# A change to a kernel

A Trainium2 kernel in raw Bass. Each change is traced through the code before it is run; then its result is given, and at the end why.

## The inputs

From the reference program:

~~~python
kernel_name = 'mk_adaln_attn_ffn_d2_seqx_r8_8de148'
~~~

The reference program's inputs, by name, type and shape:

~~~text
x: float32 [16, 128, 128]
cond_1024: float32 [16, 128]
L0_attn_key: float32 [256, 2, 128]
L0_attn_value: float32 [256, 2, 128]
L0_attn_in_proj_weight: float32 [384, 128]
L0_attn_out_weight: float32 [128, 128]
L0_cond2_weight_matrix: float32 [256, 128]
L0_cond2_W_proj: float32 [128, 128]
L0_cond2_b_proj: float32 [128]
L0_ffn_W_fc: float32 [512, 128]
L0_ffn_b_fc: float32 [512]
L0_ffn_A_fc: float32 [16, 128]
L0_ffn_B_fc: float32 [512, 16]
L0_ffn_W_proj: float32 [128, 512]
L0_ffn_b_proj: float32 [128]
L0_ffn_A_proj: float32 [16, 512]
L0_ffn_B_proj: float32 [128, 16]
L1_cond_Wx: float32 [128, 128]
L1_cond_Wh: float32 [128, 128]
L1_cond_b: float32 [128]
L1_attn_w_a: float32 [128, 128]
L1_attn_w_x: float32 [128, 128]
L1_attn_w_out: float32 [128, 64]
L1_attn_mat_v_real: float32 [64, 64]
L1_attn_mat_v_imag: float32 [64, 64]
L1_attn_last_hidden_real: float32 [64]
L1_attn_last_hidden_imag: float32 [64]
L1_cond2_Wxz: float32 [128, 128]
L1_cond2_bxz: float32 [128]
L1_cond2_Whz: float32 [128, 128]
L1_cond2_bhz: float32 [128]
L1_cond2_Wxr: float32 [128, 128]
L1_cond2_bxr: float32 [128]
L1_cond2_Whr: float32 [128, 128]
L1_cond2_bhr: float32 [128]
L1_cond2_Wxh: float32 [128, 128]
L1_cond2_bxh: float32 [128]
L1_cond2_Whh: float32 [128, 128]
L1_cond2_bhh: float32 [128]
L1_cond2_Whq: float32 [128, 128]
L1_cond2_bhq: float32 [128]
L1_ffn_Win: float32 [128, 64]
L1_ffn_bin_: float32 [64]
L1_ffn_W1: float32 [64, 16]
L1_ffn_b1: float32 [64, 16]
L1_ffn_W2: float32 [64, 16]
L1_ffn_b2: float32 [64]
L1_ffn_Wout: float32 [64, 128]
L1_ffn_bout: float32 [128]
~~~

## The kernel

This version passes the check below. Parts that the changes do not touch are left out, as marked.

~~~python
from contextlib import ExitStack
import numpy as np
import concourse.bass as bass
import concourse.mybir as mybir
F32 = mybir.dt.float32
F16 = mybir.dt.float16
BF16 = mybir.dt.bfloat16
I32 = mybir.dt.int32
ACT = mybir.ActivationFunctionType
ALU = mybir.AluOpType
AX = mybir.AxisListType
B, T, D = 16, 128, 128
TOK = B * T
NH, HD = 16, 8
F = 512
FB = F // 128
R = 16
NI = 64
NK = 8
CT = 8
CH = CT * B
NCH = T // CT
TILE = 512
NT = TOK // TILE
HB = B // 2
NEWTON_FIRST = 2
NEWTON_PER_CHUNK = 2
NEWTON_SCALED = 20
NEWTONS = 28
NEWTON_SCALE = 1.9
GROUPS = ((0, 128), (128, 384), (512, 512), (1024, 512), (1536, 512))
GROUP_AT = {0: 2, 3: 3, 6: 4}
RSQRT_MAGIC = float(0x5f3759df)
RSQRT_STEPS = 3
QMAX = 127.0
ROUND = 12582912.0
def bc(ap, axis, n):
    v = ap.unsqueeze(axis)
    return v.to_broadcast(list(v.shape[:axis]) + [n] + list(v.shape[axis + 1:]))
def build(nc, d, out):
    with ExitStack() as ctx:
        def sb(name, shape, dt=F32):
            return ctx.enter_context(nc.sbuf_tensor(name, shape, dt))
        def sem(name):
            return ctx.enter_context(nc.semaphore(name))
        psum = ctx.enter_context(nc.psum_tensor("psum", [128, 8, 512], F32))
        bank = [psum[:, i, :] for i in range(8)]
        v_dram = [nc.dram_tensor("v_dram" + str(i), (128, 128), F32, kind="Internal").ap() for i in range(2)]
# ... lines 49 to 52 left out
        ident = sb("ident", [128, 128])
# ... lines 54 to 58 left out
        w_ff = sb("w_ff", [128, 2, F])
# ... lines 60 to 91 left out
        kv = sb("kv", [128, 2, 2, CH])
        v_c = sb("v_c", [128, 2, CT, 16])
# ... lines 94 to 98 left out
        prec = sb("prec", [128, NH])
        pt_par = sb("pt_par", [128, 2, 2, CH])
        attn = sb("attn", [128, NH, HD])
        attn_t = sb("attn_t", [128, CH])
        xx = sb("xx", [128, 2, 128])
        dd = sb("dd", [128, 128])
        two_i = sb("two_i", [128, 2, 128])
        exp_warm = sb("exp_warm", [128, 1])
        fro = sb("fro", [128, 4])
        wabs = sb("wabs", [128, 2, F])
        wq = sb("wq", [128, 2, F])
        wq2 = sb("wq2", [128, 2, F])
        wmax = sb("wmax", [128, 2])
# ... lines 112 to 119 left out
        u_pr = sb("u_pr", [128, B])
# ... lines 121 to 156 left out
        add = sb("add", [128, B, 2])
# ... lines 158 to 168 left out
        ld_c, ld_w, ld_u, ld_att, ld_ff, ld_v, ld_rec, ld_l1 = (
            sem(n) for n in ("ld_c", "ld_w", "ld_u", "ld_att", "ld_ff", "ld_v", "ld_rec", "ld_l1"))
        ld_x = [sem("ld_x" + str(g)) for g in range(len(GROUPS))]
        zeros_set, q_setup, h0_set, s_div = (sem(n) for n in ("zeros_set", "q_setup", "h0_set", "s_div"))
        (c_prod, c_sum, c_max, c_sub, c_exp, c_tot, c_rec, c_wts) = (
            sem(n) for n in ("c_prod", "c_sum", "c_max", "c_sub", "c_exp", "c_tot", "c_rec", "c_wts"))
        (w_abs, w_max, w_row, w_top, w_diag, w_spread, w_scale, w_quot, w_err, w_lora, w_effs) = (sem(n) for n in (
            "w_abs", "w_max", "w_row", "w_top", "w_diag", "w_spread", "w_scale", "w_quot", "w_err", "w_lora", "w_effs"))
        (u_1, u_g, u_2, u_w, n_sq, n_fro, n_neg, n_sum, n_rec, n_x0) = (sem(n) for n in (
            "u_1", "u_g", "u_2", "u_w", "n_sq", "n_fro", "n_neg", "n_sum", "n_rec", "n_x0"))
        (s_qin, s_qkv, s_kv, s_qpar, s_kbd, s_v, s_vd, s_vc, s_vbd, s_sc, s_pmax, s_psub, s_exp, s_psum, s_prec,
         s_pt, s_ptb, s_pv, s_att, s_attt, s_attc, s_o, s_res) = (sem(n) for n in (
             "s_qin", "s_qkv", "s_kv", "s_qpar", "s_kbd", "s_v", "s_vd", "s_vc", "s_vbd", "s_sc", "s_pmax",
             "s_psub", "s_exp", "s_psum", "s_prec", "s_pt", "s_ptb", "s_pv", "s_att", "s_attt", "s_attc", "s_o",
             "s_res"))
        (n_t, n_d, n_x, n_ev) = (sem(n) for n in ("n_t", "n_d", "n_x", "n_ev"))
        (f_lg, f_lgc, f_fc, f_ge, f_pr, f_x) = (sem(n) for n in ("f_lg", "f_lgc", "f_fc", "f_ge", "f_pr", "f_x"))
        (split_w, split_b, split_c, r_mm, r_h16, r_h, r_low) = (
            sem(n) for n in ("split_w", "split_b", "split_c", "r_mm", "r_h16", "r_h", "r_low"))
# ... lines 188 to 190 left out
             "u_mm", "u_cp", "s_init", "s_m", "s_red", "s_s", "y_mm", "x_cp", "x_1", "v_inv", "v_out"))
        (g_rmm, g_zmm, g_cmm, g_rs, g_zs, g_oz, g_hs, g_rh16, g_rh, g_rlo, g_zhs, g_h16, g_h, g_hlo) = (
            sem(n) for n in ("g_rmm", "g_zmm", "g_cmm", "g_rs", "g_zs", "g_oz", "g_hs", "g_rh16", "g_rh", "g_rlo",
                             "g_zhs", "g_h16", "g_h", "g_hlo"))
        (y_pe, y_cp, i_mm, i_cp, q_re, q_mm, q_x, w2_set, o_mm, g_mm, g_cp, stored) = (sem(n) for n in (
            "y_pe", "y_cp", "i_mm", "i_cp", "q_re", "q_mm", "q_x", "w2_set", "o_mm", "g_mm", "g_cp", "stored"))
        block = ctx.enter_context(nc.Block())
        @block.sync
        def _(sp):
            def load_x(g):
                first, n = GROUPS[g]
                at = slice(first, first + n)
                sp.dma_start(x_all[:, at], d["x"][:, at]).then_inc(ld_x[g], 16)
            load_x(0)
            for dst, src in ((w_qkv[:, :, :], "w_qkv"), (kmask[:, :], "kmask"), (w_o[:, :], "w_o"),
                             (vmask[:, :], "vmask")):
                sp.dma_start(dst, d[src]).then_inc(ld_att, 16)
            load_x(1)
            for dst, src in ((c2_w[:, :, :], "c2_w"), (c2_b[:, :], "c2_b")):
                sp.dma_start(dst, d[src]).then_inc(ld_u, 16)
            load_x(2)
            load_x(3)
            load_x(4)
            sp.dma_start(w_ff[:, :, :], d["w_ff"]).then_inc(ld_w, 16)
            for dst, src in ((a_ff[:, :], "a_ff"), (b_ff[:, :], "b_ff"), (bias_ff[:, :], "bias_ff")):
                sp.dma_start(dst, d[src]).then_inc(ld_ff, 16)
            sp.dma_start(w_rec[:, :, :], d["w_rec"]).then_inc(ld_rec, 16)
            for dst, src in ((w_rnn[:, :], "w_rnn"), (w_ax[:, :, :], "w_ax"),
                             (w_out2[:, :], "w_out2"), (v_ri[:, :, :], "v_ri"), (h0_ri[:, :], "h0_ri"),
                             (w_gx[:, :, :], "w_gx"), (b_gx[:, :, :], "b_gx"), (b_rnn[:, :], "b_rnn"), (w_q[:, :], "w_q"),
                             (b_q[:, :], "b_q"), (w_in[:, :], "w_in"), (b_in[:, :], "b_in"), (w1[:, :], "w1"),
                             (b1[:, :], "b1"), (w2[:, :], "w2"), (b2[:, :], "b2"), (w_y[:, :], "w_y"),
                             (b_y[:, :], "b_y")):
                sp.dma_start(dst, d[src]).then_inc(ld_l1, 16)
            for c in range(NCH):
                par = c % 2
                sp.wait_ge(s_v, c + 1)
                if c >= 2:
                    sp.wait_ge(s_vc, 128 * (c - 1))
                sp.dma_start(v_dram[par], kv[:, par, 1, :]).then_inc(s_vd, 16)
                sp.wait_ge(s_vd, 16 * (c + 1))
                if c >= 2:
                    sp.wait_ge(s_vbd, c - 1)
                for e in range(8):
                    sp.dma_start(v_c[16 * e:16 * e + 16, par, :, :],
                                 v_dram[par][:, 16 * e:16 * e + 16].rearrange("(o k) x -> k o x", o=CT)).then_inc(s_vc, 16)
            with sp.Fori(0, NCH // 2) as p:
                sp.wait_ge(q_x, 2 * p + 2)
                sp.dma_start(out[:, bass.ds(p * 2 * CH, 2 * CH)],
                             x_all[:, bass.ds(p * 2 * CH, 2 * CH)]).then_inc(stored, 16)
            sp.wait_ge(stored, 16 * (NCH // 2))
        W_LOADS, U_LOADS, ATT_LOADS, FF_LOADS, V_LOADS, L1_LOADS = 16 * 1, 16 * 2, 16 * 5, 16 * 3, 16 * 2, 16 * 18
        @block.gpsimd
        def _(pool):
# ... lines 245 to 265 left out
            def split_biases(step):
# ... lines 267 to 269 left out
                elif step == 1:
                    pool.tensor_tensor(b_r1[:, :, :], b_gx[:, :, :], b_s[:, 0, :, :], ALU.subtract).then_inc(split_b, 1)
                elif step == 2:
                    pool.tensor_copy(b_s[:, 1, :, :], b_r1[:, :, :]).then_inc(split_b, 1)
                else:
                    pool.tensor_tensor(b_s[:, 2, :, :], b_r1[:, :, :], b_s[:, 1, :, :], ALU.subtract).then_inc(split_b, 1)
                pool.wait_ge(split_b, step + 2)
            def k_heads(c, par):
                pool.wait_ge(s_kv, c + 1)
                if not (isinstance(c, int) and c < 2):
                    pool.wait_ge(s_sc, c - 1)
                pool.tensor_tensor(kbd[:, par, :, :, :],
                                   bc(kv[:, par, 0, :].rearrange("p (o s) -> p o s", o=CT), 2, 8),
                                   bc(bc(kmask[:, :], 1, CT), 3, 16), ALU.mult).then_inc(s_kbd, 1)
                pool.wait_ge(s_kbd, c + 1)
            def v_heads(c, par):
                pool.wait_ge(s_vc, 128 * (c + 1))
                if c >= 2:
                    pool.wait_ge(s_pv, c - 1)
                pool.tensor_tensor(vbd[:, par, :, :, :], bc(v_c[:, par, :, :].rearrange("p o (h e) -> p (o h) e", h=2), 2, 8),
                                   bc(bc(vmask[:, :], 1, 2 * CT), 3, 8), ALU.mult).then_inc(s_vbd, 1)
                pool.wait_ge(s_vbd, c + 1)
            def attention(c, par, front, back, ahead, ahead2):
                if ahead:
# ... lines 294 to 301 left out
                    split_biases(c - 8)
            pool.wait_ge(ld_att, ATT_LOADS)
            k_heads(0, 0)
            run_attention(pool, attention)
        ZEROS = 8
        def cond_psum(g):
            return bank[5 if g >= 2 else g][:, 0:GROUPS[g][1]]
        def fc_psum(t, k):
            return bank[(1, 0, 2, 3)[k]] if t == 0 else bank[2 + k % 2]
        def proj_psum(t):
            return bank[6] if 0 < t < NT - 1 else bank[7]
        FFN_AT = ({1: (2, 3), 2: (4, 5), 3: (6, 7)}, {5: (0,), 6: (1,)})
        RELU_AT = ({0: (6,), 1: (7,)}, {4: (0,), 5: (1, 2), 6: (3, 4), 7: (5,)})
        def gate(w, par):
            return bank[2 * par + w % 2][:, CH * (w // 2):CH * (w // 2) + CH]
        @block.tensor
        def _(pe):
            pe.wait_ge(zeros_set, 1)
            def cond_sum(g):
                first, n = GROUPS[g]
                pe.wait_ge(c_prod, g + 1)
                pe.matmul(cond_psum(g), ones[:, :], prod[:, first:first + n], start=True, stop=True).then_inc(c_sum, 1)
            def element_logits(step):
                if step == 0:
                    pe.wait_ge(ld_u, U_LOADS)
                    pe.wait_ge(c_sub, 1)
                    pe.matmul(bank[0][:, 0:B], c2_w[:, 0, :], cond[:, :], start=True, stop=True).then_inc(u_1, 1)
                else:
                    pe.wait_ge(u_g, 1)
                    pe.matmul(bank[0][:, B:2 * B], c2_w[:, 1, :], u_c2[:, :], start=True, stop=True).then_inc(u_2, 1)
            def weight_max(step):
                if step == 0:
                    pe.wait_ge(w_max, 1)
                    pe.matmul(bank[0][0:2, 0:128], wmax[:, :], ident[:, :], start=True, stop=True).then_inc(w_row, 1)
                else:
                    pe.wait_ge(w_diag, 1)
                    pe.matmul(bank[0][:, 128:130], ones[0:2, :], wdiag[:, :], start=True, stop=True).then_inc(w_spread, 1)
            pe.wait_ge(ld_c, 16)
            cond_sum(0)
            pe.wait_ge(n_fro, 1)
            pe.matmul(bank[7][:, 0:1], ones[:, :], fro[:, 0:1], start=True, stop=True).then_inc(n_sum, 1)
            def low_rank(part):
                pe.wait_ge(ld_ff, FF_LOADS)
                if part == 0:
                    pe.wait_ge(w_scale, 1)
                    pe.matmul(bank[0][:, :], a_ff[:, 0:128], b_ff[:, 0:F], start=True, stop=True).then_inc(w_lora, 1)
                else:
                    for k in range(FB):
                        mm = pe.matmul(bank[1][:, 128 * k:128 * k + 128], a_ff[:, 128 + 128 * k:256 + 128 * k],
                                       b_ff[:, F:F + 128], start=True, stop=True)
                    mm.then_inc(w_lora, 1)
            def newton_t(n):
                if n >= NEWTONS:
                    return
                if n == 0:
                    pe.wait_ge(n_x0, 1)
                else:
                    pe.wait_ge(n_ev, n)
                pe.matmul(bank[7][:, 0:128], a_t[:, :], xx[:, 0, :], start=True, stop=True).then_inc(n_t, 1)
            def newton_x(n):
                if n >= NEWTONS:
                    return
                pe.wait_ge(n_d, n + 1)
                pe.matmul(bank[7][:, 128:256], xx[:, 1, :], dd[:, :], start=True, stop=True)
                pe.matmul(bank[7][:, 256:384], dd[:, :], xx[:, 1, :], start=True, stop=True).then_inc(n_x, 1)
            def qkv(c, par):
                pe.wait_ge(s_qin, c + 1)
                if not (isinstance(c, int) and c == 0):
                    pe.wait_ge(s_qpar, 2 * c)
                for i in range(2):
                    pe.matmul(bank[4][:, 128 * i:128 * i + 128], w_qkv[:, i, :], qin[:, par, :], start=True, stop=True)
                pe.matmul(bank[4][:, 256:384], qin[:, par, :], w_qkv[:, 2, :], start=True, stop=True).then_inc(s_qkv, 1)
            def ff_logits(t):
                pe.wait_ge(s_res, NCH // NT * (t + 1))
                if t == 0:
                    pe.wait_ge(w_effs, 1)
                else:
                    pe.wait_ge(f_lgc, t)
# ... lines 380 to 382 left out
            def attn_o(b):
                pe.wait_ge(s_attc, b + 1)
                pe.matmul(bank[6][:, 256:384], w_o[:, :], attn_t[:, :], start=True, stop=True).then_inc(s_o, 1)
            def attention(c, par, front, back, ahead, ahead2):
                n, odd, b = NEWTON_FIRST + NEWTON_PER_CHUNK * c, 1 - par, c - 1
                if front:
                    pe.wait_ge(s_kbd, c + 1)
                    pe.wait_ge(s_qpar, 2 * c + 2)
                if back:
                    if c - 1 in GROUP_AT:
                        pe.wait_ge(c_sub, GROUP_AT[c - 1] + 1)
                    pe.wait_ge(s_exp, c)
                    for h in range(2):
                        mm = pe.transpose(bank[5][:, 128 * h:128 * h + 128], probs[:, 8 * h:8 * h + 8, :], ident[:, :])
                    mm.then_inc(s_pt, 1)
                if front:
                    for g in range(4):
                        for h in range(2):
                            for o in range(2):
                                mm = pe.matmul(psum[32 * g:32 * g + 32, 2 + h, 0:128],
                                               q_par[64 * h:64 * h + 64, par, o, 32 * g:32 * g + 32],
                                               kbd[64 * h:64 * h + 64, par, 2 * g + o, :, :],
                                               start=(o == 0), stop=(o == 1))
                    mm.then_inc(s_sc, 1)
                if not (isinstance(c, int) and c < 2):
                    attn_o(c - 2)
                newton_x(n - 1)
                if ahead:
                    qkv(c + 1, odd)
                if c in (6, 7):
                    weight_max(c - 6)
                if c == 0:
                    element_logits(1)
                if c in (NCH - 4, NCH - 3):
                    low_rank(c - NCH + 4)
                if c == NCH - 2:
                    ff_logits(0)
                if c == NCH - 1:
                    ff_fc(0, 0)
                if not front:
# ... lines 423 to 426 left out
                if back:
                    pe.wait_ge(s_ptb, 2 * c)
                    pe.wait_ge(s_vbd, c)
                if c >= 2:
                    pe.wait_ge(s_res, c - 1)
# ... lines 432 to 436 left out
                                               pt_par[:, o, h, 32 * g:32 * g + 32],
                                               vbd[:, odd, 2 * (2 * g + o) + h, :, :],
                                               start=(o == 0), stop=(o == 1))
                    mm.then_inc(s_pv, 1)
                if not front:
                    ff_fc(0, 3)
                if c in GROUP_AT:
                    cond_sum(GROUP_AT[c])
                if front:
                    newton_t(n + 1)
                if c == NCH - 1:
                    ff_fc(0, 1)
                if back:
                    pe.wait_ge(s_att, c)
                    pe.transpose(bank[6][:, 128:256], attn[:, :, :], ident[:, :]).then_inc(s_attt, 1)
                if not front:
                    ff_proj(0, 0)
                    ff_proj(0, 1)
                    attn_o(c - 1)
            def ff_fc(t, k):
                pe.wait_ge(f_lgc, t + 1)
                if t == 0:
                    if k == 0:
                        pe.wait_ge(w_effs, 2)
                    if k == 2:
                        pe.wait_ge(s_psub, NCH)
                else:
                    pe.wait_ge(f_ge, FB * t + k - 1)
                pe.matmul(fc_psum(t, k)[:, :], w_eff[:, 0, 128 * k:128 * k + 128], logits[:, t % 2, :],
                          start=True, stop=True).then_inc(f_fc, 1)
# ... lines 467 to 510 left out
            def bias(ps, w, first):
                for part in range(3):
                    pe.matmul(ps, b_s[:, part, w, :], ones_b[:, :], start=(first and part == 0), stop=False,
                              skip_group_check=True)
            def rnn_in(k, par):
                pe.matmul(bank[5][:, CH * par:CH * par + CH], w_rnn[:, :], x_all[:, bass.ds(k * CH, CH)],
                          start=True, stop=False, skip_group_check=True)
            def gate_x(w, par, c):
                pe.matmul(gate(w, par), w_gx[:, w, :], x_all[:, bass.ds(c * CH, CH)], start=False,
                          stop=False, skip_group_check=True)
# ... lines 521 to 527 left out
            def nothing():
                pass
# ... lines 530 to 536 left out
            def scan_y(parts):
                for w in parts:
                    mm = pe.matmul(bank[6][:, 0:CH], g_out[:, w, :], s_all[:, w, :, :], start=(w == 0), stop=(w == 2))
                if 2 in parts:
                    mm.then_inc(y_mm, 1)
# ... lines 542 to 635 left out
        def _(act):
# ... lines 637 to 642 left out
            def element_gelu():
                act.wait_ge(ld_u, U_LOADS)
                act.wait_ge(u_1, 1)
                act.activation(u_c2[:, :], bank[0][:, 0:B], ACT.Gelu, bias=c2_b[:, 0:1]).then_inc(u_g, 1)
                act.activation(exp_warm[:, :], ones[:, 0:1], ACT.Exp)
            def cond_exp(g):
                first, n = GROUPS[g]
                act.wait_ge(c_sub, g + 1)
                act.activation(wts[:, first:first + n], prod[:, first:first + n], ACT.Exp,
                               scale=float(D) ** -0.5).then_inc(c_exp, 1)
            def newton_ev(n):
                if n >= NEWTONS:
                    return
                act.wait_ge(n_x, n + 1)
                act.activation(xx[:, :, :], bank[7][:, 128:384], ACT.Copy).then_inc(n_ev, 1)
            def q_parts(c, par):
                for o in range(2):
                    src = bank[4][:, 0:CH].rearrange("p (g o s) -> p g o s", g=4, o=2)[:, :, o, :]
                    dst = q_par[:, par, o, :].rearrange("p (g o s) -> p g o s", g=4, o=2)[:, :, o, :]
                    act.activation(dst, src, ACT.Copy).then_inc(s_qpar, 1)
            def kv_parts(c, par):
                if not (isinstance(c, int) and c < 2):
                    act.wait_ge(s_kbd, c - 1)
                    act.wait_ge(s_vd, 16 * (c - 1))
                act.wait_ge(s_qkv, c + 1)
                act.activation(kv[:, par, 0, :], bank[4][:, 128:256], ACT.Copy).then_inc(s_kv, 1)
                act.activation(kv[:, par, 1, :].rearrange("p (n h e) -> p h n e", n=8, h=2),
                               bank[4][:, 256:384].rearrange("p (h n e) -> p h n e", h=2, n=8), ACT.Copy).then_inc(s_v, 1)
            def attention(c, par, front, back, ahead, ahead2):
                n, odd = NEWTON_FIRST + NEWTON_PER_CHUNK * c, 1 - par
# ... lines 673 to 679 left out
                if front:
                    act.wait_ge(s_psub, c + 1)
                    if back:
                        act.wait_ge(s_psum, c)
                    act.activation(probs[:, :, :], pshift[:, :, :], ACT.Exp, scale=HD ** -0.5).then_inc(s_exp, 1)
                if ahead:
                    kv_parts(c + 1, odd)
# ... lines 687 to 691 left out
                    ff_gelu(0, 1)
                if back:
                    act.wait_ge(s_attt, c)
                    act.activation(attn_t[:, :], bank[6][:, 128:256], ACT.Copy).then_inc(s_attc, 1)
                if c in GROUP_AT:
                    cond_exp(GROUP_AT[c])
                if c == 4:
                    act.wait_ge(ld_w, W_LOADS)
                    act.activation(wabs[:, :, :], w_ff[:, :, :], ACT.Abs).then_inc(w_abs, 1)
            cond_exp(0)
            act.wait_ge(zeros_set, ZEROS)
            kv_parts(0, 0)
            q_parts(0, 0)
            newton_ev(0)
            cond_exp(1)
            element_gelu()
            def ff_gelu(t, k):
                act.wait_ge(f_fc, FB * t + k + 1)
                if t == 0 and k == 0:
                    act.wait_ge(ld_ff, FF_LOADS)
                if t >= 2 and k == 0:
                    act.wait_ge(f_pr, t - 1)
                act.activation(g_ff[:, t % 2, k, :], fc_psum(t, k)[:, :], ACT.Gelu,
                               bias=bias_ff[:, k:k + 1]).then_inc(f_ge, 1)
# ... lines 716 to 718 left out
            def ff_step(t, j):
                if 2 <= j < 2 + FB:
                    ff_gelu(t, j - 2)
            act.wait_ge(ld_l1, L1_LOADS)
            act.wait_ge(h0_set, 2)
            def square_step(c1, i):
                act.wait_ge(a_y, (RSQRT_STEPS + 1) * c1 + i + 1)
                act.activation(rsq_t[:, :, :], rsq[:, :, :], ACT.Square).then_inc(a_yy, 1)
# ... lines 727 to 792 left out
                        for kk in RELU_AT[par].get(j, ()):
                            act.activation(relu[:, kk, :], s_ff[:, :], ACT.Relu, bias=b1[:, kk:kk + 1],
                                           scale=w1[:, kk:kk + 1]).then_inc(q_re, 1)
            run_ticks(act, tick)
        @block.vector
        def _(dve):
            def weights_max():
                dve.wait_ge(w_abs, 1)
                dve.wait_ge(ld_w, W_LOADS)
                dve.tensor_reduce(wmax[:, :], wabs[:, :, :], AX.X, ALU.max).then_inc(w_max, 1)
            def weights_top():
                dve.wait_ge(w_row, 1)
                dve.tensor_reduce(wtop[:, :], bank[0][0:2, 0:128], AX.X, ALU.max).then_inc(w_top, 1)
                dve.wait_ge(w_top, 1)
                dve.tensor_scalar(wdiag[:, :], ident[0:2, 0:2], wtop[:, 0:1], None, ALU.mult).then_inc(w_diag, 1)
            def weights_scale():
                dve.wait_ge(w_spread, 1)
                top = bank[0][:, 128:130]
                dve.tensor_scalar(wrem[:, 0, :], top, 1.0 / QMAX, None, ALU.mult).then_inc(s_div, 1)
                dve.wait_ge(s_div, 1)
                dve.scalar_tensor_tensor(wrem[:, 1, :], wrem[:, 0, :], -QMAX - 1, top, ALU.mult, ALU.add).then_inc(s_div, 1)
                dve.wait_ge(s_div, 2)
                dve.tensor_tensor(wrem[:, 2, :], wrem[:, 1, :], wrem[:, 0, :], ALU.add).then_inc(s_div, 1)
                dve.wait_ge(s_div, 3)
                dve.scalar_tensor_tensor(wscale[:, :], wrem[:, 2, :], 1.0 / QMAX, wrem[:, 0, :],
                                         ALU.mult, ALU.add).then_inc(w_scale, 1)
                dve.wait_ge(w_scale, 1)
                dve.reciprocal(winv[:, :], wscale[:, :]).then_inc(s_div, 1)
                dve.wait_ge(s_div, 4)
            def weights_quant(step):
                if step == 0:
                    for k in range(2):
                        dve.tensor_scalar(wq[:, k, :], w_ff[:, k, :], winv[:, k:k + 1], None, ALU.mult).then_inc(w_quot, 1)
                elif step == 1:
                    dve.wait_ge(w_quot, 2)
                    dve.tensor_scalar(wq2[:, :, :], wq[:, :, :], ROUND, ROUND, ALU.add, ALU.subtract).then_inc(q_setup, 1)
                elif step == 2:
                    dve.wait_ge(q_setup, 2)
                    dve.tensor_scalar(wq[:, :, :], wq2[:, :, :], -QMAX - 1, QMAX, ALU.max, ALU.min).then_inc(q_setup, 1)
                elif step == 3:
                    dve.wait_ge(q_setup, 3)
                    for k in range(2):
                        dve.scalar_tensor_tensor(wq2[:, k, :], wq[:, k, :], wscale[:, k:k + 1], w_ff[:, k, :],
                                                 ALU.mult, ALU.subtract).then_inc(w_err, 1)
                else:
                    dve.wait_ge(w_err, 2)
                    dve.tensor_tensor(wq[:, :, :], w_ff[:, :, :], wq2[:, :, :], ALU.add).then_inc(q_setup, 1)
            def weights_eff(k):
                dve.wait_ge(q_setup, 4)
                dve.wait_ge(w_lora, k + 1)
                dve.scalar_tensor_tensor(w_eff[:, k, :], bank[k][:, :], 2.0, wq[:, k, :],
                                         ALU.mult, ALU.add).then_inc(w_effs, 1)
            def newton_norm():
                dve.wait_ge(ld_v, V_LOADS)
                dve.tensor_tensor(dd[:, :], a_n[:, :], a_n[:, :], ALU.mult).then_inc(n_sq, 1)
                dve.wait_ge(n_sq, 1)
                dve.tensor_reduce(fro[:, 0:1], dd[:, :], AX.X, ALU.add).then_inc(n_fro, 1)
                dve.tensor_scalar(a_n[0:64, 64:128], a_n[0:64, 64:128], -1.0, None, ALU.mult).then_inc(n_neg, 1)
                dve.tensor_scalar(a_t[64:128, 0:64], a_t[64:128, 0:64], -1.0, None, ALU.mult).then_inc(n_neg, 1)
            def by_b(ap):
                return ap.rearrange("p (t b) -> p t b", b=B)
            def group(g):
                first, n = GROUPS[g]
                return slice(first, first + n), slice(first // B, (first + n) // B), n // B
            def cond_prod(g):
                at, _, n = group(g)
                dve.wait_ge(ld_x[g], 16)
                dve.tensor_tensor(by_b(prod[:, at]), by_b(x_all[:, at]), bc(cond[:, :], 1, n),
                                  ALU.mult).then_inc(c_prod, 1)
            def cond_shift(g):
                at, times, _ = group(g)
                dve.wait_ge(c_sum, g + 1)
                dve.tensor_reduce(smax[:, times], by_b(cond_psum(g)), AX.X, ALU.max).then_inc(c_max, 1)
                dve.wait_ge(c_max, g + 1)
                dve.tensor_tensor(by_b(prod[:, at]), by_b(cond_psum(g)), bc(smax[:, times], 2, B),
                                  ALU.subtract).then_inc(c_sub, 1)
            def cond_norm(g):
                at, times, _ = group(g)
                dve.wait_ge(c_exp, g + 1)
                wt = by_b(wts[:, at])
                dve.tensor_reduce(ssum[:, times], wt, AX.X, ALU.add).then_inc(c_tot, 1)
                dve.wait_ge(c_tot, g + 1)
                dve.reciprocal(srec[:, times], ssum[:, times]).then_inc(c_rec, 1)
                dve.wait_ge(c_rec, g + 1)
                dve.tensor_tensor(wt, wt, bc(srec[:, times], 2, B), ALU.mult).then_inc(c_wts, 1)
            def newton_d(n):
                if n >= NEWTONS:
                    return
                scaled = n < NEWTON_SCALED
                dve.wait_ge(n_t, n + 1)
                dve.scalar_tensor_tensor(dd[:, :], bank[7][:, 0:128], -NEWTON_SCALE if scaled else -1.0,
                                         two_i[:, 0 if scaled else 1, :], ALU.mult, ALU.add).then_inc(n_d, 1)
            def q_in(c, par):
                if c in (4, 8, 12):
                    dve.wait_ge(c_wts, 2 + c // 4)
                dve.tensor_tensor(qin[:, par, :], x_all[:, bass.ds(c * CH, CH)], wts[:, bass.ds(c * CH, CH)],
                                  ALU.mult).then_inc(s_qin, 1)
            def attn_out(b):
                dve.wait_ge(s_prec, b + 1)
                dve.wait_ge(s_pv, b + 1)
                dve.tensor_tensor(attn[:, :, :], bank[6][:, 0:128].rearrange("p (h e) -> p h e", h=NH),
                                  bc(prec[:, :], 2, HD), ALU.mult).then_inc(s_att, 1)
            def residual(b):
                dve.wait_ge(s_o, b + 1)
                xb = x_all[:, bass.ds(b * CH, CH)]
                dve.tensor_tensor(xb, bank[6][:, 256:384], xb, ALU.add).then_inc(s_res, 1)
            def ff_in(t):
                dve.wait_ge(f_lg, t + 1)
                if t >= 2:
                    dve.wait_ge(f_fc, FB * (t - 1))
                dve.tensor_tensor(by_b(logits[:, t % 2, :]), by_b(bank[0][:, :]), bc(u_pr[:, :], 1, TILE // B),
                                  ALU.add).then_inc(f_lgc, 1)
            def attention(c, par, front, back, ahead, ahead2):
# ... lines 906 to 911 left out
                if front:
                    dve.wait_ge(s_sc, c + 1)
                    sc = psum[:, 2:4, 0:128].rearrange("p k (h t) -> p k h t", h=8)
                    dve.tensor_reduce(pmax[:, :].rearrange("p (k h) -> p k h", k=2), sc, AX.X, ALU.max).then_inc(s_pmax, 1)
                if back:
                    dve.wait_ge(s_psum, c)
                    dve.reciprocal(prec[:, :], psumr[:, :]).then_inc(s_prec, 1)
                if front:
                    dve.wait_ge(s_pmax, c + 1)
                    dve.tensor_tensor(pshift[:, :, :].rearrange("p (k h) t -> p k h t", k=2), sc,
                                      bc(pmax[:, :].rearrange("p (k h) -> p k h", k=2), 3, 16),
                                      ALU.subtract).then_inc(s_psub, 1)
                if not (isinstance(c, int) and c < 2):
                    residual(c - 2)
                if front:
                    newton_d(n)
                if back:
                    attn_out(c - 1)
                if c == NCH - 2:
                    dve.wait_ge(u_w, 1)
                    ff_in(0)
                if not front:
                    residual(c - 1)
                if c in GROUP_AT:
                    cond_shift(GROUP_AT[c])
                if front:
                    newton_d(n + 1)
                if 8 <= c < 13:
                    weights_quant(c - 8)
                if c + 1 in GROUP_AT:
                    cond_prod(GROUP_AT[c + 1])
                if c - 1 in GROUP_AT:
                    cond_norm(GROUP_AT[c - 1])
                if c in (NCH - 4, NCH - 3):
                    weights_eff(c - NCH + 4)
                if c == 0:
                    dve.wait_ge(u_2, 1)
                    dve.tensor_copy(u_pr[:, :], bank[0][:, B:2 * B]).then_inc(u_w, 1)
                if c == 5:
                    weights_max()
                if c == 6:
                    weights_top()
                if c == 7:
                    weights_scale()
                if isinstance(c, int) and c == NCH - 3:
                    dve.tensor_copy(c_hi[:, :], cond[:, :]).then_inc(split_c, 1)
                    dve.wait_ge(split_c, 1)
                    dve.tensor_tensor(c_lo[:, :], cond[:, :], c_hi[:, :], ALU.subtract).then_inc(split_c, 1)
            dve.wait_ge(ld_c, 16)
            cond_prod(0)
# ... lines 962 to 968 left out
            dve.reciprocal(fro[:, 1:2], bank[7][:, 0:1]).then_inc(n_rec, 1)
            dve.wait_ge(n_rec, 1)
            dve.wait_ge(n_neg, 2)
            dve.tensor_scalar(xx[:, 0, :], a_t[:, :], fro[:, 1:2], 2.0, ALU.mult, ALU.mult)
            dve.tensor_scalar(xx[:, 1, :], a_n[:, :], fro[:, 1:2], 2.0, ALU.mult, ALU.mult).then_inc(n_x0, 1)
            dve.wait_ge(ld_att, ATT_LOADS)
            dve.tensor_scalar(two_i[:, 0, :], ident[:, :], 2 * NEWTON_SCALE, None, ALU.mult)
            dve.tensor_scalar(two_i[:, 1, :], ident[:, :], 2.0, None, ALU.mult).then_inc(q_setup, 1)
            dve.wait_ge(q_setup, 1)
            newton_d(0)
            cond_shift(1)
            dve.wait_ge(zeros_set, ZEROS)
            cond_norm(1)
            newton_d(1)
# ... lines 983 to 986 left out
            def ff_out(t):
                dve.wait_ge(f_pr, t + 1)
                xt = x_all[:, TILE * t:TILE * t + TILE]
                dve.scalar_tensor_tensor(xt, proj_psum(t)[:, :], bias_ff[:, FB:FB + 1], xt,
                                         ALU.add, ALU.add).then_inc(f_x, 1)
            dve.wait_ge(ld_l1, L1_LOADS)
            dve.tensor_copy(h0_3[:, 1:3], h0_ri[:, :]).then_inc(h0_set, 1)
            dve.tensor_scalar(h0_3[:, 0:1], h0_ri[:, 1:2], -1.0, None, ALU.mult).then_inc(h0_set, 1)
            ff_out(0)
            def ff_step(t, j):
                if j == 0 and t >= 2:
                    ff_out(t - 1)
                if j == 0:
                    ff_in(t)
# ... lines 1001 to 1014 left out
            def magnitude(c1):
                dve.wait_ge(a_sq, c1 + 1)
                dve.tensor_tensor(mag[:, :, :], ax2[:, :, 0, :], ax2[:, :, 1, :], ALU.add).then_inc(a_mag, 1)
            def rsqrt_guess(c1):
                dve.wait_ge(a_mag, c1 + 1)
                dve.tensor_scalar(rsq[:, :, :].bitcast(I32), mag[:, :, :].bitcast(I32), -0.5, RSQRT_MAGIC,
                                  ALU.mult, ALU.add).then_inc(a_y, 1)
            def rsqrt_u(c1, i):
                dve.wait_ge(a_yy, RSQRT_STEPS * c1 + i + 1)
                dve.scalar_tensor_tensor(rsq_u[:, :, :], rsq_t[:, :, :], -0.5, mag[:, :, :],
                                         ALU.mult, ALU.mult).then_inc(a_myy, 1)
            def rsqrt_y(c1, i):
                dve.wait_ge(a_myy, RSQRT_STEPS * c1 + i + 1)
                dve.scalar_tensor_tensor(rsq[:, :, :], rsq_u[:, :, :], 1.5, rsq[:, :, :],
                                         ALU.add, ALU.mult).then_inc(a_y, 1)
            def scan_root(c1):
                dve.wait_ge(a_y, (RSQRT_STEPS + 1) * (c1 + 1))
                dve.tensor_tensor(root[:, :, :], mag[:, :, :], rsq[:, :, :], ALU.mult).then_inc(a_root, 1)
            def scan_inputs(c1, par):
                dve.wait_ge(a_root, c1 + 1)
                dve.wait_ge(a_cp, c1 + 1)
                dve.tensor_tensor(xc[:, par, 1:3, 1:CT + 1, :].rearrange("p c t b -> p c (t b)"), ax[:, 1, :, :],
                                  bc(root[:, 1, :], 1, 2), ALU.mult).then_inc(a_xc, 1)
            def a_denominator(c1):
                dve.wait_ge(a_mag, c1 + 1)
                dve.tensor_scalar(den_a[:, :], mag[:, 0, :], 1.0, None, ALU.add).then_inc(a_den, 1)
            def a_inverse(c1, half):
                dve.wait_ge(a_den, c1 + 1)
                at = slice(NI // 2 * half, NI // 2 * half + NI // 2)
                dve.reciprocal(inv_a[:, at], den_a[:, at]).then_inc(a_inv, 1)
            def gate_factor(c1):
                dve.wait_ge(a_inv, 2 * c1 + 2)
                dve.tensor_tensor(fac_a[:, :], root[:, 0, :], inv_a[:, :], ALU.mult).then_inc(a_fac, 1)
# ... lines 1048 to 1055 left out
            def scan_start(c2):
                dve.wait_ge(u_cp, c2 + 1)
                dve.tensor_tensor(s_w[:, :, :], s_end[:, :, :], u_first[:, :, :], ALU.add).then_inc(s_init, 1)
                dve.wait_ge(s_init, c2 + 1)
                dve.wait_ge(a_a4, c2 + 1)
# ... lines 1061 to 1073 left out
            def result(pair, half):
                dve.wait_ge(q_mm, pair + 1)
                at = bass.ds(pair * 2 * CH + half * CH, CH)
                dve.scalar_tensor_tensor(x_all[:, at], bank[7][:, 256 + CH * half:256 + CH * half + CH], b_y[:, 0:1],
                                         x_all[:, at], ALU.add, ALU.add).then_inc(q_x, 1)
            def scan_all(c2, h):
                dve.wait_ge(s_m, CT * c2 + CT)
                rows = slice(64 * h, 64 * h + 64)
                m = m3[rows, :, :, :].rearrange("p (t b) c k -> p k c t b", t=CT)
                dve.tensor_tensor(s_all[rows, 0:2, :, HB * h:HB * h + HB], m[:, 0], m[:, 1], ALU.add).then_inc(s_s, 1)
# ... lines 1084 to 1195 left out
def run_attention(eng, attention):
    def one(c):
        attention(c, c % 2, c < NCH, c >= 1, c + 1 < NCH, c + 2 < NCH)
    for c in range(NCH + 1):
        one(c)
def run_ticks(eng, tick):
    def one(k):
        tick(k, k % 2, k < NCH, 1 <= k <= NCH, 2 <= k <= NCH + 1, 3 <= k <= NCH + 2, 4 <= k <= NCH + 3,
             5 <= k <= NCH + 4, (k - 5) // 2)
    for k in range(7):
        one(k)
    with eng.Fori(1, NCH // 2 - 3) as i:
        tick(2 * i + 5, 1, True, True, True, True, True, True, i)
        tick(2 * i + 6, 0, True, True, True, True, True, True, i)
    for k in range(NCH - 1, NCH + 5):
        one(k)
def kernel(**inputs):
# ... lines 1213 to 1262 left out
    d = {k: nc.dram_tensor("in_" + k, v.shape, mybir.dt.from_np(v.dtype), kind="ExternalInput").ap()
         for k, v in arrays.items()}
    out = nc.dram_tensor("out_t", (D, TOK), F32, kind="ExternalOutput").ap()
# ... lines 1266 to 1269 left out
~~~

## The check

Each version is built for the chip and then run in the instruction-level simulator with its race detector on. The run must end, and the outputs must be finite and agree with the reference within bounds. A version can fail by a data race, a semaphore race, a deadlock, NaN or inf, wrong values, a read of memory that it has not written, or a refusal by the build. The simulator fills memory that was never written with NaN and refuses most reads of bytes that still belong to an earlier tile. The race detector takes semaphore waits and drains, with what follows from them, as order. Queue order serves between TensorE's matmuls and transposes, except in the row-tile case below; on another engine it does not order a compute instruction's write after an earlier compute instruction's read, whatever the distance. It also counts as data races, when nothing orders them, two engines on one PSUM bank and 32-partition quadrant, reads included; two matmuls from different row tiles of one tiling mode into one bank and quadrant; and two Pool instructions in which different Q7 cores both read or both write the same 16 partitions, the cores being counted from each operand's start partition. A wait on an engine's compute instruction covers its earlier compute instructions. Most reads of SBUF or PSUM bytes last written under another tensor's name are refused, padding included.

## Change 1, to the kernel above

~~~diff
--- before.py
+++ after.py
@@ -25,9 +25,9 @@
 HB = B // 2
 NEWTON_FIRST = 2
 NEWTON_PER_CHUNK = 2
-NEWTON_SCALED = 20
-NEWTONS = 28
-NEWTON_SCALE = 1.9
+NEWTON_SCALES = (1.9, 1.68, 1.3, 1.0)
+NEWTON_COUNTS = (20, 1, 1, 4)
+NEWTONS = sum(NEWTON_COUNTS)
 GROUPS = ((0, 128), (128, 384), (512, 512), (1024, 512), (1536, 512))
 GROUP_AT = {0: 2, 3: 3, 6: 4}
 RSQRT_MAGIC = float(0x5f3759df)
@@ -102,7 +102,7 @@
         attn_t = sb("attn_t", [128, CH])
         xx = sb("xx", [128, 2, 128])
         dd = sb("dd", [128, 128])
-        two_i = sb("two_i", [128, 2, 128])
+        two_i = sb("two_i", [128, len(NEWTON_SCALES), 128])
         exp_warm = sb("exp_warm", [128, 1])
         fro = sb("fro", [128, 4])
         wabs = sb("wabs", [128, 2, F])
@@ -172,8 +172,8 @@
         zeros_set, q_setup, h0_set, s_div = (sem(n) for n in ("zeros_set", "q_setup", "h0_set", "s_div"))
         (c_prod, c_sum, c_max, c_sub, c_exp, c_tot, c_rec, c_wts) = (
             sem(n) for n in ("c_prod", "c_sum", "c_max", "c_sub", "c_exp", "c_tot", "c_rec", "c_wts"))
-        (w_abs, w_max, w_row, w_top, w_diag, w_spread, w_scale, w_quot, w_err, w_lora, w_effs) = (sem(n) for n in (
-            "w_abs", "w_max", "w_row", "w_top", "w_diag", "w_spread", "w_scale", "w_quot", "w_err", "w_lora", "w_effs"))
+        (w_abs, w_max, w_row, w_top, w_diag, w_spread, w_scale, w_quot, w_round, w_err, w_lora, w_effs) = (sem(n) for n in (
+            "w_abs", "w_max", "w_row", "w_top", "w_diag", "w_spread", "w_scale", "w_quot", "w_round", "w_err", "w_lora", "w_effs"))
         (u_1, u_g, u_2, u_w, n_sq, n_fro, n_neg, n_sum, n_rec, n_x0) = (sem(n) for n in (
             "u_1", "u_g", "u_2", "u_w", "n_sq", "n_fro", "n_neg", "n_sum", "n_rec", "n_x0"))
         (s_qin, s_qkv, s_kv, s_qpar, s_kbd, s_v, s_vd, s_vc, s_vbd, s_sc, s_pmax, s_psub, s_exp, s_psum, s_prec,
@@ -194,6 +194,10 @@
                              "g_zhs", "g_h16", "g_h", "g_hlo"))
         (y_pe, y_cp, i_mm, i_cp, q_re, q_mm, q_x, w2_set, o_mm, g_mm, g_cp, stored) = (sem(n) for n in (
             "y_pe", "y_cp", "i_mm", "i_cp", "q_re", "q_mm", "q_x", "w2_set", "o_mm", "g_mm", "g_cp", "stored"))
+        def v_blocks(queue, c, par):
+            for e in range(8):
+                queue.dma_start(v_c[16 * e:16 * e + 16, par, :, :],
+                                v_dram[par][:, 16 * e:16 * e + 16].rearrange("(o k) x -> k o x", o=CT)).then_inc(s_vc, 16)
         block = ctx.enter_context(nc.Block())
         @block.sync
         def _(sp):
@@ -222,7 +226,7 @@
                              (b1[:, :], "b1"), (w2[:, :], "w2"), (b2[:, :], "b2"), (w_y[:, :], "w_y"),
                              (b_y[:, :], "b_y")):
                 sp.dma_start(dst, d[src]).then_inc(ld_l1, 16)
-            for c in range(NCH):
+            for c in range(1, NCH):
                 par = c % 2
                 sp.wait_ge(s_v, c + 1)
                 if c >= 2:
@@ -231,9 +235,7 @@
                 sp.wait_ge(s_vd, 16 * (c + 1))
                 if c >= 2:
                     sp.wait_ge(s_vbd, c - 1)
-                for e in range(8):
-                    sp.dma_start(v_c[16 * e:16 * e + 16, par, :, :],
-                                 v_dram[par][:, 16 * e:16 * e + 16].rearrange("(o k) x -> k o x", o=CT)).then_inc(s_vc, 16)
+                v_blocks(sp, c, par)
             with sp.Fori(0, NCH // 2) as p:
                 sp.wait_ge(q_x, 2 * p + 2)
                 sp.dma_start(out[:, bass.ds(p * 2 * CH, 2 * CH)],
@@ -305,7 +307,7 @@
             run_attention(pool, attention)
         ZEROS = 8
         def cond_psum(g):
-            return bank[5 if g >= 2 else g][:, 0:GROUPS[g][1]]
+            return bank[min(g, 1)][:, 0:GROUPS[g][1]]
         def fc_psum(t, k):
             return bank[(1, 0, 2, 3)[k]] if t == 0 else bank[2 + k % 2]
         def proj_psum(t):
@@ -320,6 +322,8 @@
             def cond_sum(g):
                 first, n = GROUPS[g]
                 pe.wait_ge(c_prod, g + 1)
+                if g >= 2:
+                    pe.wait_ge(c_sub, g)
                 pe.matmul(cond_psum(g), ones[:, :], prod[:, first:first + n], start=True, stop=True).then_inc(c_sum, 1)
             def element_logits(step):
                 if step == 0:
@@ -331,7 +335,7 @@
                     pe.matmul(bank[0][:, B:2 * B], c2_w[:, 1, :], u_c2[:, :], start=True, stop=True).then_inc(u_2, 1)
             def weight_max(step):
                 if step == 0:
-                    pe.wait_ge(w_max, 1)
+                    pe.wait_ge(w_max, 2)
                     pe.matmul(bank[0][0:2, 0:128], wmax[:, :], ident[:, :], start=True, stop=True).then_inc(w_row, 1)
                 else:
                     pe.wait_ge(w_diag, 1)
@@ -389,8 +393,6 @@
                     pe.wait_ge(s_kbd, c + 1)
                     pe.wait_ge(s_qpar, 2 * c + 2)
                 if back:
-                    if c - 1 in GROUP_AT:
-                        pe.wait_ge(c_sub, GROUP_AT[c - 1] + 1)
                     pe.wait_ge(s_exp, c)
                     for h in range(2):
                         mm = pe.transpose(bank[5][:, 128 * h:128 * h + 128], probs[:, 8 * h:8 * h + 8, :], ident[:, :])
@@ -409,10 +411,12 @@
                 newton_x(n - 1)
                 if ahead:
                     qkv(c + 1, odd)
-                if c in (6, 7):
-                    weight_max(c - 6)
+                if c in (6, 8):
+                    weight_max(c // 8)
                 if c == 0:
                     element_logits(1)
+                if c in GROUP_AT:
+                    cond_sum(GROUP_AT[c])
                 if c in (NCH - 4, NCH - 3):
                     low_rank(c - NCH + 4)
                 if c == NCH - 2:
@@ -440,8 +444,6 @@
                     mm.then_inc(s_pv, 1)
                 if not front:
                     ff_fc(0, 3)
-                if c in GROUP_AT:
-                    cond_sum(GROUP_AT[c])
                 if front:
                     newton_t(n + 1)
                 if c == NCH - 1:
@@ -695,16 +697,20 @@
                     act.activation(attn_t[:, :], bank[6][:, 128:256], ACT.Copy).then_inc(s_attc, 1)
                 if c in GROUP_AT:
                     cond_exp(GROUP_AT[c])
-                if c == 4:
+                if c == 1:
                     act.wait_ge(ld_w, W_LOADS)
                     act.activation(wabs[:, :, :], w_ff[:, :, :], ACT.Abs).then_inc(w_abs, 1)
             cond_exp(0)
             act.wait_ge(zeros_set, ZEROS)
             kv_parts(0, 0)
+            act.wait_ge(s_v, 1)
+            act.dma_start(v_dram[0], kv[:, 0, 1, :]).then_inc(s_vd, 16)
             q_parts(0, 0)
             newton_ev(0)
             cond_exp(1)
             element_gelu()
+            act.wait_ge(s_vd, 16)
+            v_blocks(act, 0, 0)
             def ff_gelu(t, k):
                 act.wait_ge(f_fc, FB * t + k + 1)
                 if t == 0 and k == 0:
@@ -796,10 +802,10 @@
             run_ticks(act, tick)
         @block.vector
         def _(dve):
-            def weights_max():
+            def weights_max(k):
                 dve.wait_ge(w_abs, 1)
                 dve.wait_ge(ld_w, W_LOADS)
-                dve.tensor_reduce(wmax[:, :], wabs[:, :, :], AX.X, ALU.max).then_inc(w_max, 1)
+                dve.tensor_reduce(wmax[:, k:k + 1], wabs[:, k, :], AX.X, ALU.max).then_inc(w_max, 1)
             def weights_top():
                 dve.wait_ge(w_row, 1)
                 dve.tensor_reduce(wtop[:, :], bank[0][0:2, 0:128], AX.X, ALU.max).then_inc(w_top, 1)
@@ -825,20 +831,20 @@
                         dve.tensor_scalar(wq[:, k, :], w_ff[:, k, :], winv[:, k:k + 1], None, ALU.mult).then_inc(w_quot, 1)
                 elif step == 1:
                     dve.wait_ge(w_quot, 2)
-                    dve.tensor_scalar(wq2[:, :, :], wq[:, :, :], ROUND, ROUND, ALU.add, ALU.subtract).then_inc(q_setup, 1)
+                    dve.tensor_scalar(wq2[:, :, :], wq[:, :, :], ROUND, ROUND, ALU.add, ALU.subtract).then_inc(w_round, 1)
                 elif step == 2:
-                    dve.wait_ge(q_setup, 2)
-                    dve.tensor_scalar(wq[:, :, :], wq2[:, :, :], -QMAX - 1, QMAX, ALU.max, ALU.min).then_inc(q_setup, 1)
+                    dve.wait_ge(w_round, 1)
+                    dve.tensor_scalar(wq[:, :, :], wq2[:, :, :], -QMAX - 1, QMAX, ALU.max, ALU.min).then_inc(w_round, 1)
                 elif step == 3:
-                    dve.wait_ge(q_setup, 3)
+                    dve.wait_ge(w_round, 2)
                     for k in range(2):
                         dve.scalar_tensor_tensor(wq2[:, k, :], wq[:, k, :], wscale[:, k:k + 1], w_ff[:, k, :],
                                                  ALU.mult, ALU.subtract).then_inc(w_err, 1)
                 else:
                     dve.wait_ge(w_err, 2)
-                    dve.tensor_tensor(wq[:, :, :], w_ff[:, :, :], wq2[:, :, :], ALU.add).then_inc(q_setup, 1)
+                    dve.tensor_tensor(wq[:, :, :], w_ff[:, :, :], wq2[:, :, :], ALU.add).then_inc(w_round, 1)
             def weights_eff(k):
-                dve.wait_ge(q_setup, 4)
+                dve.wait_ge(w_round, 3)
                 dve.wait_ge(w_lora, k + 1)
                 dve.scalar_tensor_tensor(w_eff[:, k, :], bank[k][:, :], 2.0, wq[:, k, :],
                                          ALU.mult, ALU.add).then_inc(w_effs, 1)
@@ -878,10 +884,16 @@
             def newton_d(n):
                 if n >= NEWTONS:
                     return
-                scaled = n < NEWTON_SCALED
+                s = sum(n >= sum(NEWTON_COUNTS[:i]) for i in range(1, len(NEWTON_COUNTS)))
                 dve.wait_ge(n_t, n + 1)
-                dve.scalar_tensor_tensor(dd[:, :], bank[7][:, 0:128], -NEWTON_SCALE if scaled else -1.0,
-                                         two_i[:, 0 if scaled else 1, :], ALU.mult, ALU.add).then_inc(n_d, 1)
+                if s:
+                    dve.wait_ge(q_setup, len(NEWTON_SCALES))
+                dve.scalar_tensor_tensor(dd[:, :], bank[7][:, 0:128], -NEWTON_SCALES[s],
+                                         two_i[:, s, :], ALU.mult, ALU.add).then_inc(n_d, 1)
+            def newton_tables(part):
+                for s in range(1, len(NEWTON_SCALES)) if part else (0,):
+                    dve.tensor_scalar(two_i[:, s, :], ident[:, :], 2 * NEWTON_SCALES[s], None,
+                                      ALU.mult).then_inc(q_setup, 1)
             def q_in(c, par):
                 if c in (4, 8, 12):
                     dve.wait_ge(c_wts, 2 + c // 4)
@@ -925,6 +937,27 @@
                     residual(c - 2)
                 if front:
                     newton_d(n)
+                if c in GROUP_AT:
+                    cond_shift(GROUP_AT[c])
+                if c == 0:
+                    dve.wait_ge(u_2, 1)
+                    dve.tensor_copy(u_pr[:, :], bank[0][:, B:2 * B]).then_inc(u_w, 1)
+                if c == 1:
+                    newton_tables(1)
+                if c - 1 in GROUP_AT:
+                    cond_norm(GROUP_AT[c - 1])
+                if c + 1 in GROUP_AT:
+                    cond_prod(GROUP_AT[c + 1])
+                if c in (2, 5):
+                    weights_max(c // 5)
+                if c == 6:
+                    weights_top()
+                if c == 8:
+                    weights_scale()
+                if 8 <= c < 13:
+                    weights_quant(c - 8)
+                if c in (NCH - 3, NCH - 2):
+                    weights_eff(c - NCH + 3)
                 if back:
                     attn_out(c - 1)
                 if c == NCH - 2:
@@ -932,27 +965,8 @@
                     ff_in(0)
                 if not front:
                     residual(c - 1)
-                if c in GROUP_AT:
-                    cond_shift(GROUP_AT[c])
                 if front:
                     newton_d(n + 1)
-                if 8 <= c < 13:
-                    weights_quant(c - 8)
-                if c + 1 in GROUP_AT:
-                    cond_prod(GROUP_AT[c + 1])
-                if c - 1 in GROUP_AT:
-                    cond_norm(GROUP_AT[c - 1])
-                if c in (NCH - 4, NCH - 3):
-                    weights_eff(c - NCH + 4)
-                if c == 0:
-                    dve.wait_ge(u_2, 1)
-                    dve.tensor_copy(u_pr[:, :], bank[0][:, B:2 * B]).then_inc(u_w, 1)
-                if c == 5:
-                    weights_max()
-                if c == 6:
-                    weights_top()
-                if c == 7:
-                    weights_scale()
                 if isinstance(c, int) and c == NCH - 3:
                     dve.tensor_copy(c_hi[:, :], cond[:, :]).then_inc(split_c, 1)
                     dve.wait_ge(split_c, 1)
@@ -972,8 +986,7 @@
             dve.tensor_scalar(xx[:, 0, :], a_t[:, :], fro[:, 1:2], 2.0, ALU.mult, ALU.mult)
             dve.tensor_scalar(xx[:, 1, :], a_n[:, :], fro[:, 1:2], 2.0, ALU.mult, ALU.mult).then_inc(n_x0, 1)
             dve.wait_ge(ld_att, ATT_LOADS)
-            dve.tensor_scalar(two_i[:, 0, :], ident[:, :], 2 * NEWTON_SCALE, None, ALU.mult)
-            dve.tensor_scalar(two_i[:, 1, :], ident[:, :], 2.0, None, ALU.mult).then_inc(q_setup, 1)
+            newton_tables(0)
             dve.wait_ge(q_setup, 1)
             newton_d(0)
             cond_shift(1)
~~~

### Trace

1. The hunks, in order.
   - Constants: `NEWTON_SCALES`, `NEWTON_COUNTS`, `NEWTONS` = 26.
   - `two_i` grows from 2 to 4 slots of 128 fp32.
   - New semaphore `w_round`.
   - `v_blocks(queue, c, par)`: eight DMAs, `v_dram[par]` to `v_c`, `s_vc`.
   - `sp` loop starts at c=1.
   - `cond_psum`: g>=2 moves from bank 5 to bank 1; `cond_sum` waits `c_sub` >= g.
   - `weight_max`: `w_max` >= 2, at c=6 and 8.
   - PE loses the `c_sub` wait before the probs transposes; `cond_sum` moves earlier in the chunk.
   - ACT: `wabs` at c=1; chunk 0's `v_dram` write and `v_blocks` are issued from ACT.
   - DVE: `weights_max(k)`, `w_round` for `q_setup`, `newton_d`/`newton_tables`, and the once-only work moves before `attn_out`.
   - DVE prologue: `newton_tables(0)`.

2. Newton scales. `s` counts thresholds 20, 21, 22: n=0..19 gives 0, n=20 gives 1, n=21 gives 2, n=22..25 gives 3. An eigenvalue e maps to s·e(2-e). After the 1.9 steps a converged e lies in about [0.361, 1.9]; 1.68 gives about [0.319, 1.68]; 1.3 gives about [0.697, 1.3]; four plain steps square 0.303 to 0.092, 0.0084, 7e-5 and 5e-9. The values hold with 26 steps. Consumers in `inverse` are left out.

3. `two_i`. `newton_tables(0)` writes slot 0 and `wait_ge(q_setup, 1)` precedes `newton_d(0)`. Slots 1..3 are written at c=1, taking `q_setup` to 4; n=20 comes at c=9 with `wait_ge(q_setup, 4)`. Growth is 1 KiB per partition, which is small. The quantiser now has its own counts: step 1 gives `w_round` 1, step 2 waits 1 and gives 2, step 3 waits 2, step 4 gives 3, `weights_eff` waits 3.

4. Does bank 1 get overwritten before its reader is done? `cond_sum(2)` at c=0 waits `c_prod` 3 and `c_sub` 2, and `cond_shift(1)` is that second increment. Groups 3 and 4 wait `c_sub` 3 and 4. `low_rank(1)` writes bank 1 at c=13 with no `c_sub` wait of its own, but PE has waited `w_scale` 1 at c=12, which DVE issues at c=8, after `cond_shift(4)` at c=6. That wait covers the read.

5. The removed wait `c_sub` before the transposes protected bank 5 from the cond group's readers. Cond groups no longer enter bank 5, so the hazard left with the use.

6. Bank 0. `u_pr` is copied at DVE c=0; `weight_max(0)` at PE c=6 waits `w_max` 2, from DVE c=5, which covers the copy. `weight_max(1)` waits `w_diag` 1, after `weights_top` has read the row. `low_rank(0)` waits `w_scale`, after both reads of `top`. `ff_logits(0)` waits `w_effs` 1, now from DVE c=13. `weights_eff(1)` at c=14 reads bank 1, and `ff_fc(0, 0)` waits `w_effs` 2.

7. Does the moved DVE work form a cycle?
   - c=0: `cond_shift(2)` needs `c_sum` 3, issued by PE after `element_logits(1)` (`u_g`, ACT prologue), before any need of that chunk's later DVE work.
   - c=1: `cond_norm(2)` needs `cond_exp(2)` from ACT c=0.
   - c=2: `weights_max(0)` needs `wabs` from ACT c=1; that follows `s_attt` 1 and so DVE c=1 only.
   - c=4: `cond_norm(3)` needs ACT c=3, which needs PE and DVE of c=3.
   - c=6: PE does `weight_max(0)` (DVE c=5), then `cond_sum(4)`; DVE does `cond_shift(4)`, then `weights_top`.
   - c=8: `weights_scale` needs `w_spread`, issued mid-chunk with `w_diag` from c=6.
   - c=13 and 14: `weights_eff` needs `w_lora` 1 and 2 from PE c=12 and 13.
   No cycle in the printed lines.

8. `s_vd` with two issuers. ACT's DMA raises it to 16. ACT waits `s_vd` 16 before `attention(0)`, whose `kv_parts(1)` raises `s_v` to 2, and only then may SP issue the chunk 1 write. So the first 16 belong to ACT alone, and SP's wait for 32 needs both. `kv_parts(2)` waits 16 and `kv_parts(3)` 32, both unambiguous.

9. `s_vc` with two issuers. ACT issues eight DMAs for chunk 0, total 128. SP at c=1 waits `s_v` 2 and `s_vd` 32, then issues eight more on `s_vc`. Is there a wait on chunk 0's block copies between? SP's `wait_ge(s_vc, 128 * (c - 1))` applies only from c=2. ACT after `v_blocks(act, 0, 0)` waits on nothing from `s_vc`; `kv_parts(1)` skips its `c<2` waits and needs `s_qkv` 2, which PE issues before its first `s_vbd` wait at c=1. The printed ACT wait in chunk 0, `s_psub` 1, goes back to `s_sc` 1 and `s_kbd` 1, from the Pool prologue. So SP's chunk 1 increments can be in flight with ACT's chunk 0 increments.

10. Who waits at the intermediate value? `v_heads(0, 0)` on Pool: `pool.wait_ge(s_vc, 128 * (c + 1))`, i.e. 128. Eight increments from ACT, eight from SP, or a mixture can make 128. SP at c=2 waits `s_vc` 128 before it overwrites `v_dram[0]`, which ACT's eight DMAs read; SP's own eight from c=1 could meet that wait. The `s_vbd` 1 wait comes only after that write is issued.

11. Could issue order rescue it? ACT's issue does precede SP's, through `s_v` 2. The Trainium skill's DMA page says completion is not ordered even within one engine's queue, and that two DMAs in flight sharing one semaphore let a wait pass on the later one's increments. Before the change all sixteen copies sat on SP's queue, with SP's wait for `s_vd` 32, raised by a later DMA of that queue, between chunk 0's and chunk 1's; the detector accepted that, so with that wait it evidently credits one queue's order. Across ACT's and SP's queues that credit has no basis.

12. Remaining: `v_dram[0]` is read after ACT's `s_vd` 16, `kv[:, 0, 1, :]` after `s_v` 1; ACT may issue plain DMAs. `v_c[:, 0]` is rewritten by SP at c=2 after `s_vbd` 1.

13. Weighing: arithmetic, banks and wait cycles close. The one open place is `s_vc`, raised from two queues with Pool and SP waiting at 128. Timing likely favours ACT's copies finishing first, so values would come out right; a detector that asks which increments can meet a wait should object. The ambiguous wait is met before its data consequence on `v_dram[0]`. The forecast is a semaphore race, with doubt over whether the detector treats ordered issue as enough.

Verdict before the run: it fails with a semaphore race (chance of passing: 36 in 100).

### Result

The version failed with a semaphore race.

~~~text
SemaphoreRace: SP (I-89) increments semaphore 154:s_vc from 128 to 144 and is not ordered after Pool (I-317)'s wait for it >= 128, which can be met by Activation (I-3908) (incremented it to 16), Activation (I-3909) (incremented it to 32), Activation (I-3910) (incremented it to 48), Activation (I-3911) (incremented it to 64), Activation (I-3912) (incremented it to 80), Activation (I-3913) (incremented it to 96), Activation (I-3914) (incremented it to 112), Activation (I-3915) (incremented it to 128) and also by Activation (I-3909) (incremented it to 32), Activation (I-3910) (incremented it to 48), Activation (I-3911) (incremented it to 64), Activation (I-3912) (incremented it to 80), Activation (I-3913) (incremented it to 96), Activation (I-3914) (incremented it to 112), Activation (I-3915) (incremented it to 128) and this update: on hardware the wait may pass after either.
~~~

## Trying a fix

Steps 9 to 11 found this fault. SP (I-89) is the chunk 1 copy that can take `s_vc` to 144; Activation I-3908 to I-3915 are chunk 0's eight; Pool (I-317) is `v_heads(0, 0)`. SP must see 128 before its own copies.

~~~diff
--- before.py
+++ after.py
@@ -236,4 +236,6 @@
                 if c >= 2:
                     sp.wait_ge(s_vbd, c - 1)
+                if c == 1:
+                    sp.wait_ge(s_vc, 128)
                 v_blocks(sp, c, par)
             with sp.Fori(0, NCH // 2) as p:
~~~

SP issues its first copies only after ACT's eight have given 128, so its increments follow all that Pool's wait counts, and later counts come from SP alone, as before the change. ACT issues its copies without needing chunk 1's blocks, so no cycle arises. SP's own wait at c=2 is covered too. The remaining risk is a second fault behind this one, in the moved bank 1 work or the 26 Newton steps. Chance of passing: 83 in 100.

The patched version passed the check.

The run confirms that SP's wait for 128 before chunk 1's copies closes the reported race; no chip run was made. It is a cure for that pair, and gives up the overlap of the two chunks' block copies. "SP must see 128" is too strong: a semaphore of chunk 0's own would serve too.

## Why change 1 failed

The deciding rule: an increment that a wait does not count, but that can help meet it, must be ordered after that wait, or after the increments which it counted. The message reports the missing first order; the patch supplies the second. In the kernel before the change SP issued chunk 0's and chunk 1's copies alike, with its wait for `s_vd` 32 between them; likely the checker credited that queue's order through that wait.

A chip could be harmed: the Trainium skill's DMA page says DMAs in flight sharing a semaphore can let a wait pass before the earlier data lands, so `vbd` could be built from stale `v_c` (not run). Later chunks still share `s_vc` in the patched version, each behind SP's wait for `s_vd`.

The trace in hindsight. Steps 9 and 10 decided it and hold: SP has no `s_vc` wait at c=1, and a mixture can meet Pool's wait for 128. Step 10's second ambiguous wait, SP's at c=2, is not in the message; in the patched version SP has already seen 128 by then. The result settles the doubt in step 13: ordered issue from ACT to SP does not satisfy the checker. Step 11's "evidently credits one queue's order" stays an inference, which fits both passing runs. Steps 7 and 9 rested partly on left-out attention lines.

To carry over. When some DMAs of a counted stream move to another issuing engine, check every wait on their shared semaphore for later increments from the other queue that could already be in flight. Ordered issue does not order the landings.
